# A change to a kernel

A Trainium2 kernel in Tile for eight cores. Each change is traced through the code before it is run; then its result is given, and at the end why.

## The inputs

From the reference program:

~~~python
kernel_name = 'mk_cond_seq_d2_seqx_r2_caf0f7'
~~~

The reference program's inputs, by name, type and shape, before any split over the cores:

~~~text
x: bfloat16 [16, 512, 512]
cond_2048: bfloat16 [16, 1024]
mask_BxS_ff1: bfloat16 [16, 512]
mask_BxSx1_fk1: bfloat16 [16, 512, 1]
L0_cond_norm_w: bfloat16 [512]
L0_cond_norm_b: bfloat16 [512]
L0_cond_q_w: bfloat16 [512, 512]
L0_cond_q_b: bfloat16 [512]
L0_cond_k_w: bfloat16 [512, 512]
L0_cond_k_b: bfloat16 [512]
L0_cond_v_w: bfloat16 [512, 512]
L0_cond_v_b: bfloat16 [512]
L0_cond_emb_w: bfloat16 [1024, 1024]
L0_cond_emb_b: bfloat16 [1024]
L0_cond_sb_norm_w: bfloat16 [512]
L0_cond_sb_norm_b: bfloat16 [512]
L0_cond_out_w: bfloat16 [512, 512]
L0_cond_out_b: bfloat16 [512]
L1_cond_ln_w: bfloat16 [512]
L1_cond_ln_b: bfloat16 [512]
L1_cond_Wq: bfloat16 [512, 512]
L1_cond_bq: bfloat16 [512]
L1_cond_Wk: bfloat16 [512, 512]
L1_cond_bk: bfloat16 [512]
L1_cond_Wv: bfloat16 [512, 512]
L1_cond_bv: bfloat16 [512]
L1_cond_W_emb: bfloat16 [1024, 1024]
L1_cond_b_emb: bfloat16 [1024]
L1_cond_ln2_w: bfloat16 [512]
L1_cond_ln2_b: bfloat16 [512]
L1_cond_W_out: bfloat16 [512, 512]
L1_cond_b_out: bfloat16 [512]
~~~

## The kernel

This version passes the check below.

~~~python
import numpy as np
import concourse.bass as bass
import concourse.tile as tile
from concourse import mybir
from concourse.libnrt import ArmIdentity, get_dma_mask_from_physical
F32 = mybir.dt.float32
BF = mybir.dt.bfloat16
ALU = mybir.AluOpType
ACTF = mybir.ActivationFunctionType
ENG = mybir.EngineType
AX = mybir.AxisListType
P = 128
T = 512
D = 512
NT = 4
KT = 4
H0, L0D = 16, 32
EPS = 1e-5
NB = 2
CORES = 8
def input_shard_spec():
    a = ("core_a", "core_b", "hbm")
    return {
        "x": (a, None, None),
        "cond_2048": (a, None),
        "mask_BxS_ff1": (a, None),
        "mask_BxSx1_fk1": (a, None, None),
    }
def _phys_of_rank(arm, rank):
    want = arm.logical - arm.logical % 8 + rank
    base = int(arm) - int(arm) % 8
    for k in range(base, base + 8):
        other = ArmIdentity(k, n=128)
        if other.logical == want:
            return other.pa
    raise AssertionError("rank not on this chip")
class Kern:
    def __init__(self, tc, ins, outs):
        self.tc, self.nc, self.ins, self.out = tc, tc.nc, ins, outs[0]
    def load(self):
        nc, ins = self.nc, self.ins
        c = self.const
        self.xs = [c.tile([P, NT, D], BF, name=f"x{b}") for b in range(NB)]
        src = [ins["x"][b].rearrange("(t p) d -> p t d", p=P) for b in range(NB)]
        self.W = {}
        for n in ("L0_cond_q_w", "L0_cond_k_w", "L0_cond_v_w", "L0_cond_out_w",
                  "L1_cond_Wq", "L1_cond_Wk", "L1_cond_Wv", "L1_cond_W_out"):
            self.W[n] = c.tile([P, KT, D], BF, name="w_" + n)
        for n in ("L0_cond_emb_w", "L1_cond_W_emb"):
            self.W[n] = c.tile([P, 8, 2 * D], BF, tag="emb", name="w_" + n)
        def ld(eng, n):
            eng.dma_start(out=self.W[n][:], in_=ins[n].rearrange("(k p) o -> p k o", p=P))
        self.rows = [c.tile([32, P], BF, name="rows0"), c.tile([P, P], BF, name="rows1")]
        self.col = {}
        self.nrows = [0, 0]
        def row(eng, i, key, ap, n):
            at = self.nrows[i]
            eng.dma_start(out=self.rows[i][at : at + n, :], in_=ap)
            self.col[key] = (i, at, n)
            self.nrows[i] += n
        def vec(n):
            return ins[n].rearrange("(k p) -> k p", p=P)
        for t in (0, 2):
            nc.sync.dma_start(out=self.xs[0][:, t : t + 2, :], in_=src[0][:, t : t + 2, :])
        for n in ("L0_cond_norm_w", "L0_cond_norm_b", "L0_cond_q_b", "L0_cond_k_b"):
            row(nc.scalar, 0, n, vec(n), 4)
        ld(nc.sync, "L0_cond_q_w")
        row(nc.gpsimd, 0, "mask0", ins["mask_BxS_ff1"].rearrange("b (t p) -> (b t) p", p=P), 8)
        ld(nc.sync, "L0_cond_k_w")
        ld(nc.sync, "L0_cond_v_w")
        self.brow = {}
        def br(eng, n):
            self.brow[n] = c.tile([P, D], BF, name="br_" + n)
            eng.dma_start(out=self.brow[n][:], in_=ins[n].rearrange("(o d) -> o d", o=1).broadcast_to([P, D]))
        br(nc.scalar, "L0_cond_v_b")
        nc.sync.dma_start(out=self.xs[1][:], in_=src[1])
        def rows_late():
            row(nc.sync, 1, "cond", ins["cond_2048"].rearrange("b (k p) -> (b k) p", p=P), 16)
            for n, k in (("L0_cond_sb_norm_w", 4), ("L0_cond_sb_norm_b", 4), ("L0_cond_emb_b", 8),
                         ("L1_cond_ln_w", 4), ("L1_cond_ln_b", 4), ("L1_cond_bq", 4),
                         ("L1_cond_ln2_w", 4), ("L1_cond_ln2_b", 4), ("L1_cond_b_emb", 8)):
                row(nc.sync, 1, n, vec(n), k)
            row(nc.sync, 1, "mask1", ins["mask_BxSx1_fk1"].rearrange("b (t p) o -> (b t) (p o)", p=P), 8)
        def weights_late():
            ld(nc.sync, "L0_cond_emb_w")
            br(nc.sync, "L0_cond_out_b")
            for n in ("L0_cond_out_w", "L1_cond_Wk", "L1_cond_Wv", "L1_cond_Wq"):
                ld(nc.sync, n)
            br(nc.sync, "L1_cond_bv")
            br(nc.sync, "L1_cond_b_out")
            ld(nc.sync, "L1_cond_W_out")
            ld(nc.sync, "L1_cond_W_emb")
        self.rows_late, self.weights_late = rows_late, weights_late
    def consts(self):
        nc, c = self.nc, self.const
        self.ident = c.tile([P, P], BF, name="ident")
        nc.gpsimd.memset(self.ident[:], 0.0)
        nc.gpsimd.affine_select(out=self.ident[:], in_=self.ident[:], compare_op=ALU.not_equal, fill=1.0,
                                base=0, pattern=[[-1, P]], channel_multiplier=1)
        self.ones = c.tile([1, P], BF, name="ones")
        nc.gpsimd.memset(self.ones[:], 1.0)
        self.mhalf = c.tile([P, 8], F32, name="mhalf")
        nc.gpsimd.memset(self.mhalf[:], -0.5)
        self.att_bd = []
        for i in range(NB):
            t = c.tile([P, 4, 130], BF, name=f"attbd{i}")
            nc.gpsimd.memset(t[:], 0.0)
            nc.gpsimd.memset(t[0:64, :, 128:129], 1.0)
            nc.gpsimd.memset(t[64:128, :, 129:130], 1.0)
            self.att_bd.append(t)
        self.cols = [c.tile([P, P], F32, name=f"cols{i}") for i in range(2)]
    def make_cols(self, i):
        nc, n = self.nc, self.nrows[i]
        pt = self.ps.tile([P, P], BF, tag="g", name=f"pt_rows{i}")
        nc.tensor.transpose(pt[:, :n], self.rows[i][:n, :], self.ident[:n, :n])
        nc.vector.tensor_copy(self.cols[i][:, :n], pt[:, :n])
    def C(self, key, i=None, n=1):
        w, at, cnt = self.col[key]
        if i is None:
            return self.cols[w][:, at : at + cnt]
        return self.cols[w][:, at + i : at + i + n]
    def mask_prep(self, m):
        nc, c = self.nc, self.const
        t = c.tile([P, 8], F32, name="t_" + m)
        nc.vector.tensor_scalar(t[:], self.C(m), -1.0, 1e6, ALU.add, ALU.mult)
        e, w = self.ew[m], self.mw[m]
        nc.scalar.activation(e[:], t[:], ACTF.Exp)
        nc.vector.tensor_tensor(w[:], e[:], self.C(m), ALU.mult)
    def cond_prep(self):
        nc, c = self.nc, self.const
        u = c.tile([P, 16], F32, name="u_c")
        nc.vector.tensor_scalar(u[:], self.C("cond"), 0.5, None, ALU.mult)
        th = c.tile([P, 16], F32, name="th_c")
        nc.scalar.activation(th[:], u[:], ACTF.Tanh)
        nc.vector.scalar_tensor_tensor(self.scT[:], th[:], 1.0, u[:], ALU.add, ALU.mult)
    LAT = 0.17
    INF = 1e9
    def op(self, eng, dur, ready, fn):
        at = ready + self.LAT
        if eng == "T":
            at = max(at, self.tpe)
            self.tpe = at + dur
        else:
            iv = self.busy[eng]
            for a, e in iv:
                if e <= at:
                    continue
                if a - at >= dur:
                    break
                at = max(at, e)
            iv.append((at, at + dur))
            iv.sort()
        self.ops.append((at, len(self.ops), fn))
        return at + dur
    def probe(self, eng, dur, ready):
        at = ready + self.LAT
        for a, e in self.busy[eng]:
            if e <= at:
                continue
            if a - at >= dur:
                break
            at = max(at, e)
        return at + dur
    def take(self, tag):
        pool = self.gslots() if tag == "g" else self.slots[tag]
        i = min(range(len(pool)), key=lambda k: pool[k])
        at = pool[i]
        assert at < self.INF, tag
        pool[i] = self.INF
        return pool, i, at
    def gslots(self):
        if self.att_left == 0 and min(self.slots["sc"]) < min(self.slots["g"]):
            return self.slots["sc"]
        return self.slots["g"]
    def gtile(self, sl, shape, dt, name):
        if sl[0] is self.slots["sc"]:
            return self.tile(self.pss, shape, dt, "sc", name)
        return self.tile(self.ps, shape, dt, "g", name)
    @staticmethod
    def free(slot, at):
        slot[0][slot[1]] = at
    def need(self, *tags):
        for tag in tags:
            while min(self.slots[tag]) >= self.INF:
                yield "t", tag
    def spawn(self, prio, gen):
        self.threads.append([prio, len(self.threads), gen, 0.0, "g", None])
    def advance(self):
        while self.threads:
            best = None
            for th in self.threads:
                prio, n, gen, ready, slot, key = th
                if key is not None and key[0] == "t":
                    ready = min(self.slots[key[1]])
                    if ready >= self.INF:
                        continue
                elif key is not None:
                    if key[1] not in self.done:
                        continue
                    ready = max(ready, self.done[key[1]])
                if slot == "sc":
                    ready = max(ready, sorted(self.slots["sc"])[1])
                elif slot == "g":
                    ready = max(ready, min(self.gslots()))
                k = (0, prio, n) if ready + self.LAT <= self.tpe + 0.02 else (1, ready, prio)
                if best is None or k < best[0]:
                    best = (k, th)
            th = best[1]
            try:
                r = next(th[2])
            except StopIteration:
                self.threads.remove(th)
                continue
            th[3], th[4], th[5] = 0.0, "-", None
            if isinstance(r, tuple) and r[0] in ("w", "t"):
                th[5] = r
            elif isinstance(r, tuple):
                th[3], th[4] = r
            else:
                th[3], th[4] = r, "g"
    def emit(self, lo, hi):
        for at, n, fn in sorted((o for o in self.ops if lo <= o[0] < hi), key=lambda o: o[:2]):
            fn()
    class Lazy:
        def __init__(self, make):
            self.make, self.t = make, None
        def __getitem__(self, k):
            if self.t is None:
                self.t = self.make()
            return self.t[k]
    def tile(self, pool, shape, dt, tag, name, **kw):
        return self.Lazy(lambda: pool.tile(shape, dt, tag=tag, name=name, **kw))
    def wtile(self, shape, dt, tag, name):
        return self.tile(self.work, shape, dt, tag, name, bufs=len(self.slots[tag]))
    def emb(self, L, ready):
        nc, c = self.nc, self.const
        wn, bn, gn, sn = (("L0_cond_emb_w", "L0_cond_emb_b", "L0_cond_sb_norm_w", "L0_cond_sb_norm_b"),
                          ("L1_cond_W_emb", "L1_cond_b_emb", "L1_cond_ln2_w", "L1_cond_ln2_b"))[L]
        yield ready
        sl = self.take("g")
        pe = self.gtile(sl, [P, 8, 2], F32, f"pe{L}")
        rhs = self.scT[:].rearrange("p (b k) -> p k b", b=2)
        def mm(j):
            for k in range(8):
                nc.tensor.matmul(pe[:, j, :], self.W[wn][:, k, j * P : (j + 1) * P], rhs[:, k, :],
                                 start=(k == 0), stop=(k == 7))
        r = max(ready, sl[2])
        for j in range(8):
            r = self.op("T", 0.22, r if j == 0 else 0, lambda j=j: mm(j))
            if j % 2 == 1:
                yield 0.0, "-"
        e = c.tile([P, 8, 2], F32, name=f"e{L}")
        half = c.tile([P, 4, 2], F32, name=f"half{L}")
        G = c.tile([P, 4, 2], F32, name=f"G{L}")
        S = c.tile([P, 4, 2], F32, name=f"S{L}")
        def col(key, n):
            return self.C(key).rearrange("p (j o) -> p j o", o=1).broadcast_to([P, n, 2])
        v = nc.vector
        r = self.op("D", 0.1, r, lambda: v.tensor_tensor(e[:], pe[:], col(bn, 8), ALU.add))
        self.free(sl, r)
        r = self.op("D", 0.08, r, lambda: v.tensor_scalar(half[:], e[:, 0:4, :], 1.0, 0.5, ALU.add, ALU.mult))
        self.op("D", 0.08, r, lambda: v.tensor_tensor(G[:], half[:], col(gn, 4), ALU.mult))
        r = self.op("D", 0.08, r, lambda: v.tensor_tensor(S[:], half[:], col(sn, 4), ALU.mult))
        r = self.op("D", 0.08, r, lambda: v.scalar_tensor_tensor(S[:], e[:, 4:8, :], 0.5, S[:], ALU.mult, ALU.add))
        self.GS[L] = (G, S)
        self.done["emb", L] = r
    def ln(self, src, ts, name, ready):
        nc = self.nc
        n = len(ts)
        yield from self.need("z")
        sl = self.take("z")
        mv = self.tile(self.small, [P, 2, 2], F32, "mv", f"mv_{name}")
        rs = self.tile(self.small, [P, 2], F32, "rs", f"rs_{name}")
        z = self.wtile([P, 2, D], BF, "z", f"z_{name}")
        r = 0
        for i, t in enumerate(ts):
            st = self.tile(self.small, [P, 6], F32, "st", f"st_{name}{t}")
            r1 = self.op("D", 0.6, ready[i], lambda st=st, t=t: nc.vector.bn_stats(st[:], src[:, t, :]))
            r1 = self.op("D", 0.08, r1, lambda st=st, i=i: nc.vector.bn_aggr(mv[:, i, :], st[:]))
            r = max(r, r1)
        def rstd():
            nc.gpsimd.tensor_scalar(rs[:, :n], mv[:, :n, 1], EPS, None, ALU.add)
            nc.gpsimd.tensor_tensor(rs[:, :n], rs[:, :n], self.mhalf[:, 0:n], ALU.pow)
        r = self.op("P", 1.0, r, rstd)
        rz = []
        for i, t in enumerate(ts):
            at = max(r, sl[2])
            e = "P" if self.probe("P", 1.54, at) < self.probe("D", 0.33, at) else "D"
            eng = nc.gpsimd if e == "P" else nc.vector
            rz.append(self.op(e, 1.54 if e == "P" else 0.33, at, lambda i=i, t=t, eng=eng: eng.tensor_scalar(
                z[:, i, :], src[:, t, :], mv[:, i, 0:1], rs[:, i : i + 1], ALU.subtract, ALU.mult)))
        self.rz = (z, sl, max(rz))
    def affine(self, eng, out, in_, w, b):
        nc = self.nc
        if eng == "A":
            nc.scalar.activation(out, in_, ACTF.Identity, scale=w, bias=b)
        else:
            nc.vector.tensor_scalar(out, in_, w, b, ALU.mult, ALU.add)
    def xpose(self, z, zs, n, name, r):
        nc = self.nc
        sl = self.take("g")
        pt = self.gtile(sl, [P, KT, n * P], BF, f"pt_{name}")
        def tr(k):
            for i in range(n):
                nc.tensor.transpose(pt[:, k, i * P : (i + 1) * P], z[:, i, k * P : (k + 1) * P], self.ident[:])
        r = max(r, sl[2])
        ends = []
        for k in range(KT):
            ends.append(self.op("T", 0.07 * n, r if k == 0 else 0, lambda k=k: tr(k)))
        self.free(zs, ends[-1])
        return pt, ends[-1], sl
    def to_xT(self, src, ts, wn, bn, xT, name, ready):
        yield from self.ln(src, ts, name, ready)
        rz = self.rz
        yield rz[2]
        self.to_xT2(rz, ts, wn, bn, xT, name)
    def to_xT2(self, rz, ts, wn, bn, xT, name):
        n, t0 = len(ts), ts[0] * P
        z, zs, r = rz
        pt, end, sl = self.xpose(z, zs, n, name, r)
        r = 0
        da, dd = 0.27 + 0.09 * n, 0.06 + 0.13 * n
        for k in range(KT):
            e = "A" if self.probe("A", da, end) < self.probe("D", dd, end) else "D"
            r = max(r, self.op(e, da if e == "A" else dd, end, lambda k=k, e=e: self.affine(
                e, xT[:, k, t0 : t0 + n * P], pt[:, k, :], self.C(wn, k), self.C(bn, k))))
        self.free(sl, r)
        self.rx = r
    def proj(self, lhs, rhs, n, name, ready, more=None):
        nc = self.nc
        sl = self.take("g")
        pt = self.gtile(sl, [P, 512], F32, name)
        def mm():
            for k in range(KT):
                nc.tensor.matmul(pt[:, :n], lhs(k), rhs(k), start=(k == 0), stop=(k == KT - 1 and more is None))
        idle = max(ready, sl[2]) - max(self.tpe, sl[2] + self.LAT) - 0.3
        if n == 512 and idle > 0.5:
            w = self.W["L0_cond_q_w"]
            def keep():
                for i in range(min(8, int(idle / 0.27))):
                    nc.tensor.matmul(pt[:, :n], self.ident[:], w[:, 0, :n], start=True, stop=True)
            self.op("T", idle, sl[2], keep)
        end = self.op("T", 0.05 + 0.9 * n / 512, max(ready, sl[2]), mm)
        if more is not None:
            end = self.op("T", 0.25, more[1], lambda: more[0](pt))
        return pt, end, sl
    def front0(self, b):
        nc = self.nc
        yield from self.need("xT")
        xs_, qs, ks, vs = (self.take(t) for t in ("xT", "QT", "KT", "V"))
        xT = self.wtile([P, KT, T], BF, "xT", f"xT0_{b}")
        QT = self.wtile([P, 4, T], BF, "QT", f"QT{b}")
        KTt = self.wtile([P, 4, T], BF, "KT", f"KT{b}")
        V = self.wtile([P, NT, H0, 33], BF, "V", f"V0_{b}")
        self.q0[b] = (QT, KTt, V, qs, ks, vs)
        rx = 0
        zs = []
        for ts in ([0, 1], [2, 3]):
            yield from self.ln(self.xs[b], ts, f"a{b}{ts[0]}", [2.5 + 0.4 * (t // 2) for t in ts] if b == 0 else [10.5, 10.5])
            zs.append(self.rz)
        if b == 0:
            self.op("D", 0.4, 5.5, self.prep0)
        for ts, rz in zip(([0, 1], [2, 3]), zs):
            yield rz[2]
            self.to_xT2(rz, ts, "L0_cond_norm_w", "L0_cond_norm_b", xT, f"a{b}{ts[0]}")
            rx = max(rx, self.rx)
        def ew(t):
            nc.gpsimd.tensor_copy(V[:, t, :, 32:33], self.ew["mask0"][:, b * 4 + t : b * 4 + t + 1].rearrange("p (a o) -> p a o", a=1).broadcast_to([P, H0, 1]))
        def qk(g):
            for i, (dst, wn, bn) in enumerate(((QT, "L0_cond_q_w", "L0_cond_q_b"), (KTt, "L0_cond_k_w", "L0_cond_k_b"))):
                yield max(rx, 7.8 + 1.7 * i)
                pq, end, sl = self.proj(lambda k, wn=wn: self.W[wn][:, k, g * P : (g + 1) * P], lambda k: xT[:, k, :], T, f"pq{b}{g}", max(rx, 7.8 + 1.7 * i))
                e = "A" if self.probe("A", 0.57, end) < self.probe("D", 0.66, end) else "D"
                def evac(e=e, dst=dst, pq=pq, bn=bn):
                    if e == "A":
                        nc.scalar.activation(dst[:, g, :], pq[:], ACTF.Identity, bias=self.C(bn, g))
                    else:
                        nc.vector.tensor_scalar(dst[:, g, :], pq[:], self.C(bn, g), None, ALU.add)
                r = self.op(e, 0.57 if e == "A" else 0.66, end, evac)
                self.free(sl, r)
                self.done["qk", b, g] = max(r, self.done.get(("q", b, g), 0))
                if i == 0:
                    self.done["q", b, g] = r
                    del self.done["qk", b, g]
        def v(t):
            yield from self.need("bm")
            s = self.mw["mask0"][:, b * 4 + t : b * 4 + t + 1]
            bs = self.take("bm")
            bm = self.wtile([P, D], BF, "bm", f"bm0_{b}{t}")
            rb = self.op("P", 0.14, 7.5, lambda: ew(t))
            rb = self.op("P", 1.54, max(bs[2], 9.7), lambda: nc.gpsimd.tensor_scalar(bm[:], self.brow["L0_cond_v_b"][:], s, None, ALU.mult))
            rw = max(rx, 11.2)
            yield rw
            pv, end, sl = self.proj(lambda k: xT[:, k, t * P : (t + 1) * P], lambda k: self.W["L0_cond_v_w"][:, k, :], T, f"pv{b}{t}", rw)
            r = self.op("D", 0.66, max(end, rb), lambda: nc.vector.scalar_tensor_tensor(
                V[:, t, :, 0:32], pv[:].rearrange("p (h l) -> p h l", h=H0), s,
                bm[:].rearrange("p (h l) -> p h l", h=H0), ALU.mult, ALU.add))
            self.free(sl, r)
            self.free(bs, r)
            self.done["v", b, t] = r
            self.rv = end
        yield from qk(0)
        for t in range(NT):
            yield from v(t)
            if t == 1:
                yield from qk(1)
        for g in range(2, 4):
            yield from qk(g)
        self.free(xs_, self.tpe)
    def att0(self, b):
        nc = self.nc
        yield "w", ("qk", b, 0)
        QT, KTt, V, qs, ks, vs = self.q0[b]
        yield from self.need("y")
        ysl = self.take("y")
        y = self.wtile([P, NT, D], BF, "y", f"y0_{b}")
        self.y0[b] = (y, ysl)
        pend = []
        def av(half, g, prs, r):
            sl = self.take("g")
            py = self.gtile(sl, [P, 2, 4, 33], F32, f"py{b}{g}{half}")
            def mm():
                for j in range(2):
                    for rr in range(4):
                        for mt in range(NT):
                            nc.tensor.matmul(py[:, j, rr, :], prs[mt // 2][0][:, rr, mt % 2, j * P : (j + 1) * P], V[:, mt, 4 * g + rr, :],
                                             start=(mt == 0), stop=(mt == NT - 1))
            end = self.op("T", 0.9, max(r, sl[2]), mm)
            for pr, ps in prs:
                self.free(ps, end)
            rd = self.rcp[b][:, (half * 4 + g) * 8 : (half * 4 + g) * 8 + 8].rearrange("p (j r o) -> p j r o", j=2, o=1)
            e = self.op("D", 0.12, end, lambda: nc.vector.reciprocal(rd, py[:, :, :, 32:33]))
            e = self.op("D", 0.34, e, lambda: nc.vector.tensor_tensor(
                y[:, half * 2 : half * 2 + 2, g * P : (g + 1) * P].rearrange("p j (r l) -> p j r l", r=4),
                py[:, :, :, 0:32], rd.broadcast_to([P, 2, 4, 32]), ALU.mult))
            self.free(sl, e)
            if g == 3:
                self.done["y0", b, half] = e
            return end
        for half in range(2):
            q0 = half * 256
            for g in range(4):
                if half == 0:
                    yield "w", ("qk", b, g)
                rq = self.done["qk", b, g]
                prs, r = [], 0
                for mp in range(2):
                    yield from self.need("pr")
                    yield max(rq, min(self.slots["pr"])), "sc"
                    yield from self.need("pr")
                    psl = self.take("pr")
                    pr = self.tile(self.pp, [P, 4, 2, 256], BF, "probs", f"probs{b}{g}{half}{mp}")
                    prs.append((pr, psl))
                    s0, s1 = self.take("sc"), self.take("sc")
                    sc = [self.tile(self.pss, [P, 2, 2, 256], F32, "sc", f"sc{b}{g}{half}{mp}{i}") for i in range(2)]
                    def mm(mp=mp, sc=sc, g=g, q0=q0):
                        for j in range(2):
                            mt = 2 * mp + j
                            for rr in range(4):
                                rows = slice(32 * rr, 32 * rr + 32)
                                nc.tensor.matmul(sc[rr // 2][:, rr % 2, j, :], KTt[rows, g, mt * P : (mt + 1) * P], QT[rows, g, q0 : q0 + 256], start=True, stop=True)
                    end = self.op("T", 0.65, max(rq, s0[2], s1[2]), mm)
                    for i, sl in enumerate((s0, s1)):
                        r = self.op("A", 0.905, max(end, psl[2]), lambda i=i, pr=pr, sc=sc: nc.scalar.activation(
                            pr[:, 2 * i : 2 * i + 2, :, :], sc[i][:], ACTF.Exp))
                        self.free(sl, r)
                    if mp == 0 and pend:
                        if half == 0 and g == 1:
                            yield "w", ("v", b, 3)
                        p = pend.pop()
                        ra = max(p[3], self.done["v", b, 3])
                        yield ra
                        av(p[0], p[1], p[2], ra)
                pend.append((half, g, prs, r))
        p = pend.pop()
        yield p[3]
        end = av(*p)
        for sl in (qs, ks, vs):
            self.free(sl, end)
        self.att_left -= 1
    def post(self, L, b, y, ry, xb, dst, ts, name):
        nc = self.nc
        wn = ("L0_cond_out_w", "L1_cond_W_out")[L]
        n = len(ts)
        yield from self.ln(y, ts, f"p{name}", ry)
        z, zs, r = self.rz
        yield "w", ("emb", L)
        r = max(r, self.done["emb", L])
        G, S = self.GS[L]
        yield from self.need("hT", "th")
        yield r
        yield from self.need("hT", "th")
        hs, ths = self.take("hT"), self.take("th")
        pt, end, sl = self.xpose(z, zs, n, f"p{name}", r)
        hT = self.wtile([P, KT, 2 * P], BF, "hT", f"hT{name}")
        th = self.wtile([P, KT, 2 * P], BF, "th", f"th{name}")
        w = n * P
        rr = []
        for k in range(KT):
            da, dd = 0.27 + 0.09 * n, 0.06 + 0.13 * n
            e = "A" if self.probe("A", 2 * da, end) < self.probe("D", dd, end) else "D"
            rd = self.op(e, da if e == "A" else dd, max(end, hs[2]), lambda k=k, e=e: self.affine(
                e, hT[:, k, :w], pt[:, k, :], G[:, k, b : b + 1], S[:, k, b : b + 1]))
            ra = self.op("A", 0.27 + 0.09 * n, max(end, ths[2]), lambda k=k: nc.scalar.activation(
                th[:, k, :w], pt[:, k, :], ACTF.Tanh, scale=G[:, k, b : b + 1], bias=S[:, k, b : b + 1]))
            rr.append(max(ra, rd))
        self.free(sl, max(rr))
        r = 0
        for kk in (0, 2):
            r = max(r, self.op("D", 0.06 + 0.27 * n, max(rr[kk : kk + 2]), lambda kk=kk: nc.vector.scalar_tensor_tensor(
                th[:, kk : kk + 2, :w], th[:, kk : kk + 2, :w], 1.0, hT[:, kk : kk + 2, :w], ALU.add, ALU.mult)))
        self.free(hs, r)
        for i, t in enumerate(ts):
            yield r
            at = max(r, self.tpe) + 1.2
            byact = self.probe("A", 0.49, at + 0.25) < self.probe("D", 0.62, at)
            xr = self.xready[L, b]
            po, end, sl = self.proj(lambda k, i=i: th[:, k, i * P : (i + 1) * P], lambda k: self.W[wn][:, k, :], 512, f"po{name}{t}", r,
                                    (lambda po, t=t: nc.tensor.matmul(po[:], self.ident[:], xb[:, t, :], start=False, stop=True), xr) if byact else None)
            if byact:
                e = self.op("A", 0.49, end, lambda po=po, t=t: nc.scalar.copy(dst[:, t, :], po[:]))
            else:
                e = self.op("D", 0.62, max(end, xr), lambda po=po, t=t: nc.vector.tensor_tensor(dst[:, t, :], po[:], xb[:, t, :], ALU.add))
            self.free(sl, e)
            self.done["x", L, b, t] = e
        self.free(ths, end)
    def addbias(self, src, bn, ts, dst, r):
        e = r
        for t in ts:
            e = self.op("P", 1.11, r, lambda t=t: self.nc.gpsimd.tensor_tensor(dst[:, t, :], src[:, t, :], self.brow[bn][:], ALU.add))
        return e
    def mid(self, b, ts):
        nc = self.nc
        half = ts[-1] // 2
        yield "w", ("y0", b, half)
        if b not in self.x1:
            self.x1[b] = self.wtile([P, NT, D], BF, "x1", f"x1_{b}")
        x1 = self.x1[b]
        r = self.done["y0", b, half]
        self.xready[0, b] = max(self.xready.get((0, b), 0), self.addbias(self.xs[b], "L0_cond_out_b", ts, self.xs[b], 26.0))
        y, ysl = self.y0[b]
        yield from self.post(0, b, y, [r] * len(ts), self.xs[b], x1, ts, f"0{b}{ts[0]}")
        if ts[-1] == 3:
            self.free(ysl, self.tpe)
        if b not in self.st:
            yield from self.need("xT", "KT", "QT", "V")
            st = self.st[b] = {}
            for k, tag, shape in (("xT", "xT", [P, KT, T]), ("EK", "KT", [P, NT, D]), ("EQ", "QT", [P, 4, T]), ("V", "V", [P, NT, 4, 129])):
                st[k] = self.wtile(shape, BF, tag, f"{k}1_{b}")
                st["s", k] = self.take(tag)
        st = self.st[b]
        rs = max(st["s", k][2] for k in ("xT", "EK", "EQ", "V"))
        xT, EK, V, EQ = st["xT"], st["EK"], st["V"], st["EQ"]
        rx1 = [max(self.done["x", 0, b, t], rs) for t in ts]
        yield from self.to_xT(x1, ts, "L1_cond_ln_w", "L1_cond_ln_b", xT, f"l1{b}{ts[0]}", rx1)
        rx = self.rx
        self.xready[1, b] = max(self.xready.get((1, b), 0), self.addbias(x1, "L1_cond_b_out", ts, x1, rx))
        n, t0 = len(ts) * P, ts[0] * P
        for t in ts:
            s = self.mw["mask1"][:, b * 4 + t : b * 4 + t + 1]
            yield rx
            pk, end, sl = self.proj(lambda k, t=t: xT[:, k, t * P : (t + 1) * P], lambda k: self.W["L1_cond_Wk"][:, k, :], 512, f"pk1{b}{t}", rx)
            e1 = self.op("A", 0.48, end, lambda pk=pk, t=t: nc.scalar.activation(EK[:, t, :], pk[:], ACTF.Exp))
            self.free(sl, e1)
            yield rx
            self.op("P", 0.14, max(rs, rx - 3.0), lambda t=t: nc.gpsimd.tensor_copy(
                V[:, t, :, 128:129], self.ew["mask1"][:, b * 4 + t : b * 4 + t + 1].rearrange("p (a o) -> p a o", a=1).broadcast_to([P, 4, 1])))
            pv, end, sl = self.proj(lambda k, t=t: xT[:, k, t * P : (t + 1) * P], lambda k: self.W["L1_cond_Wv"][:, k, :], 512, f"pv1{b}{t}", rx,
                                    (lambda pv: nc.tensor.matmul(pv[:], self.ones[0:1, :], self.brow["L1_cond_bv"][0:1, :], start=False, stop=True), 0))
            byact = self.probe("A", 0.52, end) < self.probe("D", 0.66, end)
            def evac(pv=pv, t=t, s=s, byact=byact):
                src = pv[:].rearrange("p (h l) -> p h l", h=4)
                if byact:
                    nc.scalar.activation(V[:, t, :, 0:128], src, ACTF.Copy, scale=s)
                else:
                    nc.vector.tensor_scalar(V[:, t, :, 0:128], src, s, None, ALU.mult)
            e2 = self.op("A" if byact else "D", 0.52 if byact else 0.66, end, evac)
            self.free(sl, e2)
            self.done["kv1", b, t] = max(e1, e2)
        rf = 0
        for g in range(4):
            yield rx
            pq, end, sl = self.proj(lambda k, g=g: self.W["L1_cond_Wq"][:, k, g * P : (g + 1) * P], lambda k: xT[:, k, t0 : t0 + n], n, f"pq1{b}{g}", rx)
            e = self.op("A", 0.27 + 0.09 * len(ts), end, lambda pq=pq, g=g: nc.scalar.activation(
                EQ[:, g, t0 : t0 + n], pq[:, :n], ACTF.Exp, bias=self.C("L1_cond_bq", g)))
            self.free(sl, e)
            rf = max(rf, e)
        st["left"] = st.get("left", NT) - len(ts)
        if st["left"] == 0:
            self.free(st["s", "xT"], end)
        for t in ts:
            self.done["f1", b, t] = rf
    def l1(self, b):
        nc = self.nc
        for t in range(NT):
            yield "w", ("kv1", b, t)
        yield from self.need("y")
        ysl = self.take("y")
        y = self.wtile([P, NT, D], BF, "y", f"y1_{b}")
        self.y1[b] = (y, ysl)
        st, bd = self.st[b], self.att_bd[b]
        r0 = max(self.done["kv1", b, t] for t in range(NT))
        e = 0
        for q2 in range(2):
            yield r0
            sl = self.take("g")
            pa = self.gtile(sl, [P, 2, 129], F32, f"pa{b}{q2}")
            def mm(pa=pa, q2=q2):
                for j in range(2):
                    q = q2 * 2 + j
                    for t in range(NT):
                        nc.tensor.matmul(pa[:, j, :], st["EK"][:, t, q * P : (q + 1) * P], st["V"][:, t, q, :], start=(t == 0), stop=(t == NT - 1))
            end = self.op("T", 0.55, max(r0, sl[2]), mm)
            rk = self.rcp[b][:, 64 + 2 * q2 : 66 + 2 * q2].rearrange("p (j o) -> p j o", o=1)
            r1 = self.op("D", 0.1, end, lambda rk=rk, pa=pa: nc.vector.reciprocal(rk, pa[:, :, 128:129]))
            def bdw(hh, rk=rk, pa=pa, q2=q2):
                s = slice(64 * hh, 64 * hh + 64)
                nc.vector.tensor_tensor(bd[s, q2 * 2 : q2 * 2 + 2, 64 * hh : 64 * hh + 64], pa[s, :, 64 * hh : 64 * hh + 64],
                                        rk[s, :, :].broadcast_to([64, 2, 64]), ALU.mult)
            r2 = self.op("D", 0.21, r1, lambda f=bdw: f(0))
            r2 = max(r2, self.op("D", 0.21, r1, lambda f=bdw: f(1)))
            self.free(sl, r2)
            e = max(e, r2)
        for k in ("EK", "V"):
            self.free(st["s", k], end)
        self.done["bd", b] = e
    def last(self, b, ts):
        nc = self.nc
        for t in ts:
            yield "w", ("f1", b, t)
        yield "w", ("bd", b)
        st, bd, (y, ysl) = self.st[b], self.att_bd[b], self.y1[b]
        r0 = max(self.done["bd", b], max(self.done["f1", b, t] for t in ts))
        ry = []
        for t in ts:
            r = 0
            for q2 in range(2):
                yield r0
                sl = self.take("g")
                py = self.gtile(sl, [P, 2, 130], F32, f"py1{b}{t}{q2}")
                def mm(py=py, t=t, q2=q2):
                    for j in range(2):
                        q = q2 * 2 + j
                        nc.tensor.matmul(py[:, j, :], st["EQ"][:, q, t * P : (t + 1) * P], bd[:, q, :], start=True, stop=True)
                end = self.op("T", 0.15, max(r0, sl[2]), mm)
                at = 68 + 8 * t + 4 * q2
                rq = self.rcp[b][:, at : at + 4].rearrange("p (q h o) -> p q h o", q=2, o=1)
                e = self.op("D", 0.1, end, lambda py=py, rq=rq: nc.vector.reciprocal(rq, py[:, :, 128:130].rearrange("p q (h o) -> p q h o", o=1)))
                e = self.op("D", 0.34, e, lambda py=py, rq=rq, t=t, q2=q2: nc.vector.tensor_tensor(
                    y[:, t, q2 * 256 : q2 * 256 + 256].rearrange("p (q h l) -> p q h l", q=2, h=2),
                    py[:, :, 0:128].rearrange("p q (h l) -> p q h l", h=2), rq.broadcast_to([P, 2, 2, 64]), ALU.mult))
                self.free(sl, e)
                r = max(r, e)
            ry.append(r)
        st["left2"] = st.get("left2", NT) - len(ts)
        if st["left2"] == 0:
            self.free(st["s", "EQ"], end)
        x1 = self.x1[b]
        yield from self.post(1, b, y, ry, x1, x1, ts, f"1{b}{ts[0]}")
        st["left3"] = st.get("left3", NT) - len(ts)
        if st["left3"] == 0:
            self.free(ysl, self.tpe)
    def send(self, cc, si, b, ts):
        tc, nc = self.tc, self.nc
        res, recv = self.res[b], self.recv[si]
        t0, n = ts[0], len(ts)
        sem = cc.sems[si]
        ov = self.out.rearrange("(r b) t d -> b r t d", b=NB)
        for arm in tc.SwitchCoreId([ENG.Pool, ENG.SP], n=128):
            rank = arm.logical % 8
            dst = _phys_of_rank(arm, 0)
            if rank == 0:
                inc = 0
                for r in range(1, 8):
                    src = _phys_of_rank(arm, r)
                    inc += bin(get_dma_mask_from_physical(src.phys, dst.phys)).count("1")
                if not self.waited:
                    cc.wait_entry_barrier(synchronizes=[recv[:]])
                cc.wait_inc(sem, inc, acquire=[recv[:]])
                rows = slice(t0 * P, (t0 + n) * P)
                nc.sync.dma_start(out=ov[b, 0, rows, :].rearrange("(t p) d -> p t d", p=P), in_=res[:, t0 : t0 + n, :])
                nc.sync.dma_start(out=ov[b, 1:8, rows, :], in_=recv[:])
            else:
                cc.remote_dma(recv[rank - 1].rearrange("(t p) d -> p t d", p=P), res[:, t0 : t0 + n, :], remote_sem=sem, pid=dst.pnc,
                              routing_id=dst.rid, dma_engine_mask=get_dma_mask_from_physical(arm.pa.phys, dst.phys))
        self.waited = True
    def run(self):
        tc, nc = self.tc, self.nc
        with tc.tile_pool(name="const", bufs=1) as self.const, \
             tc.tile_pool(name="work", bufs=2) as self.work, \
             tc.tile_pool(name="pp", bufs=5) as self.pp, \
             tc.tile_pool(name="small", bufs=8) as self.small, \
             tc.tile_pool(name="dram", bufs=1, space=bass.MemoryType.DRAM) as dram, \
             tc.tile_pool(name="pss", bufs=3, space=bass.MemoryType.PSUM) as self.pss, \
             tc.tile_pool(name="ps", bufs=2, space=bass.MemoryType.PSUM) as self.ps:
            self.x1, self.st, self.y0, self.y1, self.q0, self.xready = {}, {}, {}, {}, {}, {}
            self.GS = {}
            self.ew, self.mw = ({m: self.const.tile([P, 8], F32, name=f"{k}_{m}") for m in ("mask0", "mask1")} for k in ("ew", "mw"))
            self.busy = {e: [] for e in "DAP"}
            self.ops = []
            self.slots = {k: [0.0] * n for k, n in dict(g=2, sc=3, pr=5, z=4, hT=3, th=4, y=3, xT=3, QT=3, KT=3, V=3, bm=4, x1=2).items()}
            self.done, self.threads, self.tpe, self.att_left = {}, [], 0.0, NB
            self.tiles = [[[0, 1], [2, 3]], [[0, 1], [2, 3]]]
            sets = [(0, [0, 1]), (0, [2, 3]), (1, [0]), (1, [1]), (1, [2]), (1, [3])]
            self.recv = [dram.tile([7, len(ts) * P, D], BF, name=f"recv{i}") for i, (b, ts) in enumerate(sets)]
            self.rcp = [self.const.tile([P, 100], F32, name=f"rcp{b}") for b in range(NB)]
            self.waited = False
            with tc.collective(replica_groups=[list(range(8))], shared_outs=[r[:] for r in self.recv], sems=len(sets)) as cc:
                self.load()
                self.consts()
                self.rows_late()
                self.weights_late()
                def prep0():
                    self.make_cols(0)
                    self.mask_prep("mask0")
                self.prep0 = prep0
                pw = self.ps.tile([P, 512], F32, tag="g", name="pwarm")
                for i in range(26):
                    nc.tensor.matmul(pw[:, 0:128], self.ident[:], self.ident[:], start=True, stop=True)
                def setup():
                    yield 20.0, "-"
                    def prep():
                        self.make_cols(1)
                        self.mask_prep("mask1")
                        self.cond_prep()
                    self.scT = self.const.tile([P, 16], BF, name="scT")
                    r = self.op("T", 0.1, 20.0, prep)
                    yield from self.emb(0, 27.0)
                    yield from self.emb(1, self.tpe + 16.0)
                self.spawn(2, self.front0(0))
                self.spawn(0, self.att0(0))
                self.spawn(3, self.front0(1))
                self.spawn(1, self.att0(1))
                self.spawn(4, setup())
                for b in range(NB):
                    for ts in self.tiles[b]:
                        self.spawn(5 + b, self.mid(b, ts))
                    self.spawn(5 + b, self.l1(b))
                    for ts in self.tiles[b] if b == 0 else [[t] for t in range(NT)]:
                        self.spawn(5 + b + 0.1 * ts[0], self.last(b, ts))
                self.advance()
                self.res = self.x1
                for i, (b, ts) in enumerate(sets):
                    self.op("P", 0.4, max(self.done["x", 1, b, t] for t in ts), lambda i=i, b=b, ts=ts: self.send(cc, i, b, ts))
                with tc.manual_schedule(engines={ENG.PE, ENG.DVE, ENG.Activation, ENG.Pool}):
                    self.emit(0, 1e9)
                if PRINT:
                    import collections
                    for e in "DAP":
                        print(e, round(sum(b - a for a, b in self.busy[e]), 1))
                    print("model end", max(o[0] for o in self.ops), {k: round(v, 1) for k, v in self.done.items() if k[0] in ("x", "y0", "qk", "bd", "emb")})
PRINT = True
def kernel(tc, ins, outs):
    Kern(tc, ins, outs).run()
~~~

## The check

Each version is built for the chip and then run in the instruction-level simulator with its race detector on. The run must end, and the outputs must be finite and agree with the reference within bounds. A version can fail by a data race, a semaphore race, a deadlock, NaN or inf, wrong values, a read of memory that it has not written, or a refusal by the build. The simulator fills memory that was never written with NaN and refuses most reads of bytes that still belong to an earlier tile. Tile gives a tile its slot at its first write; tiles of one tag take their slots in the order in which the code first writes them, while other ready work may be reordered; a deadlock over slots is found when the kernel is built. The race detector takes semaphore waits and drains, with what follows from them, as order. Queue order serves between TensorE's matmuls and transposes, except in the row-tile case below; on another engine it does not order a compute instruction's write after an earlier compute instruction's read, whatever the distance. It also counts as data races, when nothing orders them, two engines on one PSUM bank and 32-partition quadrant, reads included; two matmuls from different row tiles of one tiling mode into one bank and quadrant; and two Pool instructions in which different Q7 cores both read or both write the same 16 partitions, the cores being counted from each operand's start partition. A wait on an engine's compute instruction covers its earlier compute instructions. Most reads of SBUF or PSUM bytes last written under another tensor's name are refused, padding included.

## Change 1, to the kernel above

~~~diff
--- before.py
+++ after.py
@@ -340,9 +340,9 @@
                 for i in range(min(8, int(idle / 0.27))):
                     nc.tensor.matmul(pt[:, :n], self.ident[:], w[:, 0, :n], start=True, stop=True)
             self.op("T", idle, sl[2], keep)
-        end = self.op("T", 0.05 + 0.9 * n / 512, max(ready, sl[2]), mm)
+        end = self.op("T", 0.06 + 1.03 * n / 512, max(ready, sl[2]), mm)
         if more is not None:
-            end = self.op("T", 0.25, more[1], lambda: more[0](pt))
+            end = self.op("T", 0.27, more[1], lambda: more[0](pt))
         return pt, end, sl
     def front0(self, b):
         nc = self.nc
@@ -359,7 +359,8 @@
             yield from self.ln(self.xs[b], ts, f"a{b}{ts[0]}", [2.5 + 0.4 * (t // 2) for t in ts] if b == 0 else [10.5, 10.5])
             zs.append(self.rz)
         if b == 0:
-            self.op("D", 0.4, 5.5, self.prep0)
+            sl = self.take("g")
+            self.free(sl, self.op("D", 0.4, 5.5, self.prep0))
         for ts, rz in zip(([0, 1], [2, 3]), zs):
             yield rz[2]
             self.to_xT2(rz, ts, "L0_cond_norm_w", "L0_cond_norm_b", xT, f"a{b}{ts[0]}")
@@ -512,7 +513,7 @@
         self.free(hs, r)
         for i, t in enumerate(ts):
             yield r
-            at = max(r, self.tpe) + 1.2
+            at = max(r, self.tpe) + 1.3
             byact = self.probe("A", 0.49, at + 0.25) < self.probe("D", 0.62, at)
             xr = self.xready[L, b]
             po, end, sl = self.proj(lambda k, i=i: th[:, k, i * P : (i + 1) * P], lambda k: self.W[wn][:, k, :], 512, f"po{name}{t}", r,
@@ -718,13 +719,15 @@
                 for i in range(26):
                     nc.tensor.matmul(pw[:, 0:128], self.ident[:], self.ident[:], start=True, stop=True)
                 def setup():
-                    yield 20.0, "-"
+                    yield 20.0
                     def prep():
                         self.make_cols(1)
                         self.mask_prep("mask1")
                         self.cond_prep()
                     self.scT = self.const.tile([P, 16], BF, name="scT")
-                    r = self.op("T", 0.1, 20.0, prep)
+                    sl = self.take("g")
+                    r = self.op("T", 0.1, max(20.0, sl[2]), prep)
+                    self.free(sl, r + 0.4)
                     yield from self.emb(0, 27.0)
                     yield from self.emb(1, self.tpe + 16.0)
                 self.spawn(2, self.front0(0))
~~~

### Trace

1. The hunks, in order.
 - `proj`: modelled PE time goes from `0.05 + 0.9 * n / 512` to `0.06 + 1.03 * n / 512`, and the `more` step from 0.25 to 0.27. These feed `self.tpe`, so emission times and engine picks move.
 - `front0`, b == 0: `sl = self.take("g")` and `self.free(sl, self.op("D", 0.4, 5.5, self.prep0))` book one model slot of tag "g" (PSUM, 2 slots of one bank).
 - `post`: estimate `at` goes from +1.2 to +1.3. It only steers `byact`.
 - `setup`: `yield 20.0, "-"` becomes `yield 20.0`, so the thread asks for a "g" slot. `prep` is booked in a slot and freed at `r + 0.4`.
 No semaphore, shape, index or tile declaration changes.

2. Timing constants. `emit` sorts closures by `o[:2]`, that is by `at` and then index, and calls them. Program order, on which Tile's dependencies rest, follows modelled times. A longer duration is dangerous only if a consumer's `at` can fall before its producer's. `op` begins with `at = ready + self.LAT` and PE takes `max(at, self.tpe)`. With n = 512 a projection now lasts 1.09 instead of 0.95, and with n = 256 it lasts 0.575. Its evacuation receives `end` as ready, so it is emitted at `end + 0.17` or later. The `more` matmul follows in the same generator step at `max(more[1] + 0.17, tpe)`, after `mm` and before any other PE op. Producer before consumer therefore holds for any positive duration.

3. Hand-chosen times are not covered by that argument. First is prep0, which writes `cols[0]`, `ew` and `mw` of mask0. Run DVE for b = 0: bn_stats at 2.67–3.27, aggregate 3.44–3.52, bn_stats 3.52–4.12, aggregate 4.29–4.37; rstd on Pool 4.54–5.54; the two z ops on DVE 5.71–6.37. The second group: bn_stats 4.37–4.97, aggregate 5.14–5.22, bn_stats 6.37–6.97, aggregate 7.14–7.22, rstd on Pool 7.39–8.39, z 8.56–9.22. prep0 asks for 0.4 from 5.67; the first gap large enough is 7.22–7.62. The first reader of `cols[0]` outside prep0 is the affine of `pt_a00`.

4. Does the new booking move that affine? The first thread to run past its wait is `front0(0)`, since att0(0) and att0(1) yield "w" at once. All "g" slots are 0.0, so `take` gives slot 0 and the free sets it to 7.62. `xpose` for the first z then takes slot 1 at 0.0, so its start stays 6.37 + 0.17 = 6.54 and it ends at 7.10. The affine is emitted at 7.27, after prep0 at 7.22. The margin of 0.05 is thin, but none of the `proj` constants enters this stretch, as no projection has run. `ew(t)` asks for 7.67 or later and the bias multiply 9.87, both after 7.22.

5. Physical slots of tag "g" here. `pw` is written first, `pt_a00` at 6.54, `pt_rows0` at 7.22. The third tile needs `pw` released; its only accessors are 26 earlier matmuls on PE. The next transpose, `pt_a02`, starts at about 9.39. By then `pt_rows0` has been copied, by a `tensor_copy` earlier in the DVE queue, and no cycle forms.

6. Can the new `take("g")` hit `assert at < self.INF`? In front0 both slots are finite, as step 4 shows. In setup the take follows a resume with slot "g", whose ready is `max(20.0, min(self.gslots()))`. Only `emb` keeps a "g" slot across yields, and both `emb` calls run in the setup thread after this take. The free follows in the same step. The assertion cannot fire there.

7. setup's prep. `r = self.op("T", 0.1, max(20.0, sl[2]), prep)` places the transpose after the previous holder's modelled release, whose last reader was emitted earlier. `make_cols(1)` allocates `pt_rows1` and copies it inside the closure, before a tile in the same model slot can be emitted past `r + 0.4`. Earlier, unrelated "g" tiles could have occupied both banks while prep wanted a third, with their evacuations behind prep's DVE copy. The booking removes that exposure.

8. Could `gslots()` return the "sc" list for prep, while `make_cols` still allocates from `ps`? That needs `att_left == 0`, so both attention threads finished before setup ran. An attention block waits on two of three "sc" slots, each freed by a 0.905 exponential: about 1.81 of ACT per 0.65 of PE plus half an `av`, 0.45. Roughly 0.7 per block is left for front0(1), whose 12 projections are about 13 in all. They run out well before the 32 blocks, and setup, with priority 4, then comes before the mids. The mismatch looks unreachable, though the full schedule is not run by hand here.

9. Readers of prep's results if prep moves later. `emb(0, 27.0)` goes through `tpe`, which is past prep, so `scT` is written first. The mask1 copy on Pool uses `max(rs, rx - 3.0)`. `post` waits for "emb", itself over 2 after prep; `post`'s transposes, tanh, combination and projection, then the second `ln` with its 1.0 rstd, add several more before `rx`. `rx - 3.0` stays after prep.

10. Other tags under shifted times. "z" has 4 and mids can hold some while waiting for "emb", but `emb` needs no z. In `mid`, the needs for "xT", "KT", "QT" and "V" precede takes: three slots each, two used by the fronts, a third for b = 0; b = 1 reuses those freed by front0 and att0(0), finished earlier by priority. So no yield is expected between check and take.

11. PSUM. Banks stay 3 × 2 + 2 = 8. The `sc` writes keep each row tile in its own bank: `sc[rr // 2][:, rr % 2, j, :]` has 2 KiB per `rr % 2`. The Trainium skill's PSUM page calls for different row tiles to keep out of one bank at the same time; the layout is untouched. Reuse of a bank goes through Tile's release, so PE writes wait for ACT or DVE reads.

12. `byact` flips only choose between two paths. With ACT the residual is added by an identity matmul at `xr`; with DVE the add waits for `max(end, xr)`. Either reads `xb` after the bias add. The in-place `xs[b]` add at 26.17 or later comes after the norm's reads of front0(1), which begin near 10.7.

13. Sends are emitted at modelled completion of "x"; set, receive buffer and semaphore keep their pairing through `si`. A changed order only changes which one issues the entry barrier, through `self.waited`. The internals of the collective calls are not printed.

14. Weighing: the change makes the model more conservative and accounts for two tiles that had been unbooked. The riskiest new access is `pt_rows1` in its booked bank, closed by `max(20.0, sl[2])` and `self.free(sl, r + 0.4)`. The remaining doubt is a slot deadlock from an unforeseen reshuffle. The forecast is a pass.

Verdict before the run: it passes the check (chance of passing: 87 in 100).

### Result

The version passed the check.

## Why change 1 passed

A near version deadlocked:

~~~text
concourse.bass_interp.DeadlockException: Deadlock detected!
Tile w_L1_cond_W_emb_140 (needed by I-198, InstDMACopy from kernel.py::52) is waiting for a slot of tag 'emb' of pool 'const' (bufs=1); all of that tag's slots are held by w_L0_cond_emb_w_139.
Tile pt_rows1_602 (needed by I-603, InstMatmult from kernel.py::115) is waiting for a slot of tag 'g' of pool 'ps' (bufs=2); all of that tag's slots are held by pt_a10_577, pt_a12_589.
If the tiles on a line above must be live at the same time, raise bufs= for their tag or give some of them another tag.
[cut]
~~~

From that version to this one:

~~~diff
--- before.py
+++ after.py
@@ -360,5 +360,6 @@
             zs.append(self.rz)
         if b == 0:
-            self.op("D", 0.4, 5.5, self.prep0)
+            sl = self.take("g")
+            self.free(sl, self.op("D", 0.4, 5.5, self.prep0))
         for ts, rz in zip(([0, 1], [2, 3]), zs):
             yield rz[2]
@@ -719,5 +720,5 @@
                     nc.tensor.matmul(pw[:, 0:128], self.ident[:], self.ident[:], start=True, stop=True)
                 def setup():
-                    yield 20.0, "-"
+                    yield 20.0
                     def prep():
                         self.make_cols(1)
@@ -725,5 +726,7 @@
                         self.cond_prep()
                     self.scT = self.const.tile([P, 16], BF, name="scT")
-                    r = self.op("T", 0.1, 20.0, prep)
+                    sl = self.take("g")
+                    r = self.op("T", 0.1, max(20.0, sl[2]), prep)
+                    self.free(sl, r + 0.4)
                     yield from self.emb(0, 27.0)
                     yield from self.emb(1, self.tpe + 16.0)
~~~

The easiest place to break was `make_cols(1)` inside `prep`. It allocates `pt_rows1` from tag `g` (`bufs=2`), and its DVE copy is emitted in the same closure. The deciding rule comes from the code and the message: a third `g` tile needs one of the two earlier ones released, and the closures are emitted under `manual_schedule`, taken here to keep that order on the engines it lists.

The near version already had the longer PE times but emitted `prep` with `self.op("T", 0.1, 20.0, prep)`, unbooked. Its message says `pt_rows1_602` waits for a `g` slot held by `pt_a10_577, pt_a12_589`, the transposes of `front0(1)`. Likely each of them still had an affine behind `prep`'s own DVE or ACT work, which waits for `prep`'s transpose: affines are emitted 0.17 or more after their transposes end, and the unbooked `prep` could be emitted as soon as PE was free. The `w_L1_cond_W_emb` line is likely a consequence: `emb(0)`, the last reader of the earlier weight, follows `prep`.

Here `yield 20.0` asks for a `g` slot, `max(20.0, sl[2])` places the transpose after the modelled last read of the slot's previous holder, and `self.free(sl, r + 0.4)` keeps later tiles out of that model slot until after the copy is emitted. In the passing kernel the same unbooked `prep` stood. Only the shorter modelled durations, and hence the emission order, kept it clear of that overlap; that exact schedule is not printed.

On a chip. No chip run of this version is shown, and a pass in the simulator leaves that open.

The trace in hindsight. The forecast was right, and step 7 decided it: it names two `g` banks held, `prep` wanting a third, and "their evacuations behind prep's DVE copy". The near run shows that wait on `pt_a10` and `pt_a12`. Step 2 is false: "dangerous only if a consumer's `at` can fall before its producer's". The near version had these longer durations, and its deadlock came over a third live `g` tile, with `prep`'s transpose still emitted before its copy. Steps 3 and 4 recount correctly: prep0 at 7.22–7.62, first affine at 7.27. Steps 8 and 10 rest on estimates of the schedule, and step 13 on unprinted collective internals; the pass settles these doubts for this build and simulator run.

To carry over. When durations change in a modelled, manually emitted schedule, check that every tile written inside a closure is also booked in the model's slots; an unbooked tile can deadlock although each producer still precedes its consumer.
